# A change to a kernel

A Trainium2 kernel in raw Bass. Each change is traced through the code before it is run; then its result is given, and at the end why.

## The inputs

From the reference program:

~~~python
kernel_name = 'mk_macaron_d1_jaxref_r8_326379'
_drawn_inputs = setup_inputs
def setup_inputs(seed: int=0):
    np.random.seed(seed)
    _w = jnp.asarray
    def _L0_attn_setup():
        import jax, jax.numpy as jnp
        import numpy as np
        H = 16
        G = 4
        MAX_POS = 128
        key = jax.random.key(seed)
        ks = jax.random.split(key, 6)
        B, T, D = (8, 128, 128)
        hd = D // H
        s = 0.02
        return {'x': jax.random.normal(ks[0], (B, T, D), jnp.float32), 'Wq': jax.random.normal(ks[1], (D, D), jnp.float32) * s, 'Wk': jax.random.normal(ks[2], (hd * G, D), jnp.float32) * s, 'Wv': jax.random.normal(ks[3], (hd * G, D), jnp.float32) * s, 'Wo': jax.random.normal(ks[4], (D, D), jnp.float32) * s, 'E': jax.random.normal(ks[5], (2 * MAX_POS - 1, hd), jnp.float32) * s}
    _L0_attn_in = _L0_attn_setup()
    def _L0_ffn_setup():
        import jax, jax.numpy as jnp
        import numpy as np
        D_MODEL = 128
        M = 64
        INNER = 16
        key = jax.random.key(seed)
        ks = jax.random.split(key, 9)
        def init(k, shape, fan_in):
            bound = 1.0 / np.sqrt(fan_in)
            return jax.random.uniform(k, shape, jnp.float32, -bound, bound)
        x = jax.random.normal(ks[0], (16, 512, D_MODEL), dtype=jnp.float32)
        Win = init(ks[1], (D_MODEL, M), D_MODEL)
        bin_ = init(ks[2], (M,), D_MODEL)
        W1 = init(ks[3], (M, INNER), 1)
        b1 = init(ks[4], (M, INNER), 1)
        W2 = init(ks[5], (M, INNER), INNER)
        b2 = init(ks[6], (M,), INNER)
        Wout = init(ks[7], (M, D_MODEL), M)
        bout = init(ks[8], (D_MODEL,), M)
        return {'x': x, 'Win': Win, 'bin_': bin_, 'W1': W1, 'b1': b1, 'W2': W2, 'b2': b2, 'Wout': Wout, 'bout': bout}
    _L0_ffn_in = _L0_ffn_setup()
    _d = {'L0_attn_x': _L0_attn_in['x'], 'L0_attn_Wq': _L0_attn_in['Wq'], 'L0_attn_Wk': _L0_attn_in['Wk'], 'L0_attn_Wv': _L0_attn_in['Wv'], 'L0_attn_Wo': _L0_attn_in['Wo'], 'L0_attn_E': _L0_attn_in['E'], 'L0_ffn_Win': _L0_ffn_in['Win'], 'L0_ffn_bin_': _L0_ffn_in['bin_'], 'L0_ffn_W1': _L0_ffn_in['W1'], 'L0_ffn_b1': _L0_ffn_in['b1'], 'L0_ffn_W2': _L0_ffn_in['W2'], 'L0_ffn_b2': _L0_ffn_in['b2'], 'L0_ffn_Wout': _L0_ffn_in['Wout'], 'L0_ffn_bout': _L0_ffn_in['bout']}
    _x0 = _d['L0_attn_x']
    _d['L0_attn_x'] = jax.random.normal(jax.random.fold_in(jax.random.key(seed), 1), (2, 1024, 128), dtype=_x0.dtype)
    del _x0
    return _d
def setup_inputs(seed=0):
    import zlib
    import numpy as np
    out = dict(_drawn_inputs(seed))
    spreads = {}
    factors = {'L0_attn_Wq': 8.0,
     'L0_attn_Wk': 8.0,
     'L0_attn_Wv': 8.0,
     'L0_attn_Wo': 8.0,
     'L0_attn_E': 8.0,
     'L0_ffn_bin_': 8.0}
    for name, (base, spread) in spreads.items():
        noise = np.random.default_rng([zlib.crc32(name.encode()), seed]).standard_normal(out[name].shape)
        drawn = base * np.exp(spread * noise) if base else spread * noise
        out[name] = jnp.asarray(drawn.astype(out[name].dtype))
    for name, factor in factors.items():
        out[name] = (out[name] * factor).astype(out[name].dtype)
    return out
~~~

## The kernel

This version passes the check below. Parts that the changes do not touch are left out, as marked.

~~~python
from contextlib import ExitStack
import concourse.bass as bass
from concourse import mybir
F32 = mybir.dt.float32
BF16 = mybir.dt.bfloat16
ALU = mybir.AluOpType
ACT = mybir.ActivationFunctionType
AX_X = mybir.AxisListType.X
P = 128
B, T, D = 2, 1024, 128
H, G, HD = 16, 4, 8
REACH = 127
NE = 2 * REACH + 1
M, INNER = 64, 16
EPS = 1e-5
NT = B * T // P
QT = T // P
UNITS = B * H // 2
SETS = 4
BANK = 512
# ... lines 21 to 31 stand in the diff
SLOTS = UNITS * QT
BODY = SETS * QT
LOOP_FROM = QT
LOOPS = (SLOTS - Q_LEAD - LOOP_FROM) // BODY
# ... lines 36 to 52 left out
def slot_no(at, times=1, plus=0):
    return at[0] * (BODY * times) + (at[1] * times + plus)
def unit_no(at, times=1, plus=0):
    return at[0] * (SETS * times) + (at[1] // QT * times + plus)
def key_tile(at):
# ... lines 58 to 76 stand in the diff
        ident = sb("ident", [P, P], F32)
# ... lines 78 to 102 stand in the diff
        k_set = sb("k_set", [P, SETS, 2, T], BF16)
        v_set = sb("v_set", [P, SETS, QT, 32], F32)
        qe_stage = sb("qe_stage", [P, 2, QT, QEW], F32)
# ... lines 106 to 117 left out
        def part(cols, dt=F32):
            words = cols if dt == F32 else cols // 2
# ... lines 120 to 156 stand in the diff
        var_ready = sem("var_ready")
        rstd_ready = sem("rstd_ready")
# ... lines 159 to 162 left out
        x_biased_ready = sem("x_biased_ready")
        s_in_psum = sem("s_in_psum")
# ... lines 165 to 175 stand in the diff
        k_in_psum = sem("k_in_psum")
        v_in_psum = sem("v_in_psum")
# ... lines 178 to 189 stand in the diff
        bias_loaded = [sem(f"bias_loaded{h}") for h in range(2)]
        q_last_ready = sem("q_last_ready")
# ... lines 192 to 200 left out
        st_ready = sem("st_ready")
# ... lines 202 to 211 left out
        x2_ready = sem("x2_ready")
        out_stored = sem("out_stored")
        pool_passed = sem("pool_passed")
# ... lines 215 to 278 stand in the diff
                v = ap[bass.ds(u, 1)]
                if len(v.shape) == 3:
                    return v.rearrange("o a b -> (o a) b")
                return v.rearrange("o a b c -> (o a) b c")
            def store_and_skew(u, s, h):
                sp.wait_ge(qe_staged, 8 * u + 4 * h + 4)
                hold(sp, sp_passed)
                wait(sp, bias_loaded[h], 16 * u)
                hold(sp, sp_passed)
                z = 2 * s + h
                dst = qe_dram[z, P:P + T * QEW].rearrange("(t p w) -> p t w", p=P, w=QEW)
                sp.dma_start(dst, qe_stage[:, h, :, :]).then_inc(qe_stored[h], 16)
                sp.wait_ge(qe_stored[h], 16 * u + 16)
                hold(sp, sp_passed)
                wait(sp, st_ready, 4 * QT * (u - SETS + 1))
                hold(sp, sp_passed)
                src = bass.AP(qe_dram.tensor, z * SLOT + P - 1, [[QEW - 1, P], [P * QEW, QT], [1, WIN]])
                sp.dma_start(bias[:, s, h, :, :], src).then_inc(bias_loaded[h], 16)
            def max_rows(u, s):
                sp.wait_ge(max_step, 5 * u + 5)
                hold(sp, sp_passed)
                for h in range(2):
                    for i in range(3):
                        row = HB * h + KS + i
# ... lines 303 to 323 stand in the diff
            sp.wait_ge(out_stored, 64)
        @block.gpsimd
        def _(pool):
            pool.memset(ident[:], 0.0).then_inc(ident_zero, 1)
            pool.wait_ge(ident_zero, 1)
            pool.affine_select(out=ident[:], in_=ident[:], compare_op=ALU.not_equal, fill=1.0, base=0,
# ... lines 330 to 370 stand in the diff
                hold(pool, pool_passed)
                pool.tensor_copy(q_last[:, h, :], qe_stage[:, h, :, NE - 1:NE].rearrange("p t o -> p (t o)")
                                 ).then_inc(q_last_ready, 1)
            def fix(u, s, h):
# ... lines 375 to 382 left out
                last = q_last[:, h, :].rearrange("p (t o) -> p t o", o=1).broadcast_to([P, QT, P])
# ... lines 384 to 388 left out
            def step(i, j, static):
                if within(static, 2, UNITS):
                    keep_last(i + 2, 1)
                    fix(i + 2, (j + 2) % SETS, 1)
                if within(static, 3, UNITS):
                    keep_last(i + 3, 0)
                    fix(i + 3, (j + 3) % SETS, 0)
            for i in range(-3, 1):
                step(i, i % SETS, i)
            with pool.Fori(0, LOOPS) as turn:
                for j in range(SETS):
# ... lines 400 to 411 stand in the diff
                for c in (0, 2):
                    act.wait_ge(xnt_in_psum, 4 * f + c + 1)
# ... lines 414 to 437 stand in the diff
                wait(act, qe_stored[h], unit_no(at, 16))
                wait(act, q_last_ready, unit_no(at, 2, h - 1))
                act.copy(qe_stage[:, h, 2 * pair:2 * pair + 2, :].rearrange("p t w -> p (t w)"),
                         ps[:, MISC, :]).then_inc(qe_staged, 1)
            def slot(at, static):
                if within(static, 0):
                    for t in range(4):
                        act.wait_ge(st_ready, slot_no(at, 4, t + 1))
# ... lines 446 to 452 left out
            for c in (0, 2):
                act.wait_ge(at_in_psum, c + 1)
                act.copy(xn_t[:, c * BANK:(c + 1) * BANK], ps[:, c, :]).then_inc(at_by_act, 1)
            xn_t_copy(2)
            ffn(1)
# ... lines 458 to 477 stand in the diff
                    dve.bn_aggr(mean_var[:, t, :], stats[:, t, :]).then_inc(mean_ready, 1)
                dve.wait_ge(mean_ready, NT * (f + 1))
                dve.tensor_scalar(var_eps, mean_var[:, :, 1:2].rearrange("p t o -> p (t o)"), EPS, None,
                                  ALU.add).then_inc(var_ready, 1)
                dve.wait_ge(rstd_ready, f + 1)
                for t in range(NT):
                    dve.tensor_scalar(xn[:, t, :], src[:, t, :], mean_var[:, t, 0:1], rstd[:, t:t + 1],
                                      ALU.subtract, ALU.mult).then_inc(xn_ready, 1)
                for c in (1, 3):
                    dve.wait_ge(xnt_in_psum, 4 * f + c + 1)
# ... lines 488 to 509 stand in the diff
                    dve.scalar_tensor_tensor(out=dst[:, 4 * c:4 * c + 4, :].rearrange("p t d -> p (t d)"),
# ... lines 511 to 527 stand in the diff
                dve.tensor_copy(q_split[:, 0, cols], q32[:, cols]).then_inc(q_split_step, 1)
                dve.wait_ge(q_split_step, 5 * b + 1)
                dve.tensor_tensor(q_rest[:, cols], q32[:, cols], q_split[:, 0, cols],
                                  ALU.subtract).then_inc(q_split_step, 1)
                dve.wait_ge(q_split_step, 5 * b + 2)
                dve.tensor_copy(q_split[:, 1, cols], q_rest[:, cols]).then_inc(q_split_step, 1)
                dve.wait_ge(q_split_step, 5 * b + 3)
                dve.tensor_tensor(q32[:, cols], q_rest[:, cols], q_split[:, 1, cols],
                                  ALU.subtract).then_inc(q_split_step, 1)
                dve.wait_ge(q_split_step, 5 * b + 4)
# ... lines 538 to 596 left out
            def slot(at, static):
                if key_tile(at) == 1 and within(static, -QT):
                    copy_out(ahead(at, -QT))
                s_at = ahead(at, S_LEAD)
# ... lines 601 to 611 left out
            for c in (1, 3):
                dve.wait_ge(at_in_psum, c + 1)
                dve.tensor_copy(xn_t[:, c * BANK:(c + 1) * BANK], ps[:, c, :]).then_inc(at_by_dve, 1)
            for c in range(4):
# ... lines 616 to 622 stand in the diff
        def _(pe):
            def transposes(f):
                for c in range(4):
                    for t in range(4 * c, 4 * c + 4):
                        pe.wait_ge(xn_ready, NT * f + t + 1)
                        last = pe.transpose(ps[:, c, P * (t % 4):P * (t % 4) + P], xn[:, t, :], ident[:])
                    last.then_inc(xnt_in_psum, 1)
                pe.wait_ge(xnt_by_act, 2 * f + 2)
                pe.wait_ge(xnt_by_dve, 2 * f + 2)
            def ffn(f):
# ... lines 633 to 652 stand in the diff
                                     g_t[rows, P * (t % QT):P * (t % QT) + P], wout[rows, :], start=True, stop=True)
                    if t % 4 == 3:
# ... lines 655 to 682 stand in the diff
                    last = pe.matmul(ps[:, MISC, QEW * i:QEW * i + QEW], q_set[:, s, h, P * qt:P * qt + P],
                                     e_rows[:], start=True, stop=True)
                last.then_inc(qe_in_psum, 1)
            def scores(at, which):
# ... lines 687 to 693 left out
                while i < QT:
# ... lines 695 to 699 left out
                    last = pe.matmul(ps[:, S_BANK + 2 * which + i // 4, P * (i % 4):P * (i % 4 + n)],
# ... lines 701 to 745 left out
            def slot(at, static):
                kt = key_tile(at)
                s_at = ahead(at, S_LEAD)
# ... lines 749 to 757 left out
                if kt == 1 and within(static, -QT):
                    misc_free(at, static)
# ... lines 760 to 766 stand in the diff
                if within(static, -1):
                    weigh(ahead(at, -1))
                if within(static, 0):
# ... lines 770 to 779 left out
            pe.wait_ge(attn_ready, 2 * UNITS + 2)
            for c in range(4):
                for t in range(4 * c, 4 * c + 4):
                    b, qt = t // QT, t % QT
                    last = pe.transpose(ps[:, c, P * (t % 4):P * (t % 4) + P],
                                        attn[:, b, qt, :], ident[:])
                last.then_inc(at_in_psum, 1)
# ... lines 787 to 793 stand in the diff
            transposes(2)
            ffn(1)
def kernel(L0_attn_x, L0_attn_Wq, L0_attn_Wk, L0_attn_Wv, L0_attn_Wo, L0_attn_E, L0_ffn_Win, L0_ffn_bin_,
           L0_ffn_W1, L0_ffn_b1, L0_ffn_W2, L0_ffn_b2, L0_ffn_Wout, L0_ffn_bout):
    import numpy as np
    import concourse.bacc as bacc
# ... lines 800 to 820 stand in the diff
    feeds, args = {}, []
    for name, a in arrays.items():
        a = np.ascontiguousarray(a)
# ... lines 824 to 829 left out
~~~

## The check

Each version is built for the chip and then run in the instruction-level simulator with its race detector on. The run must end, and the outputs must be finite and agree with the reference within bounds. A version can fail by a data race, a semaphore race, a deadlock, NaN or inf, wrong values, a read of memory that it has not written, or a refusal by the build. The simulator fills memory that was never written with NaN and refuses most reads of bytes that still belong to an earlier tile.

## Change 1, to the kernel above

~~~diff
--- before.py
+++ after.py
@@ -21,11 +21,16 @@
 WIN = 3 * P
 QEW = 256
 SLOT = P + T * QEW + P
-Q_PART = (0, 0, 1, 0, 2, 1)
-K_PART = (0, 1, 0, 2, 0, 1)
+Q_PART = (0, 0, 0, 1, 1, 2)
+K_PART = (0, 1, 2, 0, 1, 0)
 KS = HD * len(Q_PART)
 KM = KS + 3
+QD = 3 * HD + 3
 HB = 64
+PE_UNITS, ACT_UNITS = 8, 4
+OWN_UNITS = INNER - PE_UNITS - ACT_UNITS
+ACT_ORDER = (0, 8, 1, 2, 9, 3, 4, 10, 5, 6, 11, 7)
+assert sorted(ACT_ORDER) == list(range(PE_UNITS + ACT_UNITS)) and OWN_UNITS == ACT_UNITS
 S_LEAD = 12
 M_LEAD = S_LEAD - 8
 Q_LEAD = 20
@@ -58,19 +63,18 @@
     return at[1] % QT
 def set_of(at):
     return at[1] // QT % SETS
-def loads_of(at):
-    return at[0] * 80 + 80 * (at[1] // BODY + 1)
+def loads_of(at, loads):
+    return at[0] * (16 * loads) + 16 * loads * (at[1] // BODY + 1)
 def within(static, lead, count=SLOTS):
     return static is None or 0 <= static + lead < count
-def macaron_attention(nc, x, Wq_t, Wk_t, Wv_t, Wo_t, E_t, k_shift, Win, b_in, W1, b1, W2, b2,
-                      Wout, b_out, out):
+def macaron_attention(nc, x, w_rows, w_channels, E_t, e_masks, k_shift, b_out, out):
     with ExitStack() as ctx:
         def sb(name, shape, dt):
             return ctx.enter_context(nc.sbuf_tensor(name, shape, dt))
         def sem(name):
             return ctx.enter_context(nc.semaphore(name))
-        q_rows = nc.dram_tensor("q_rows", [UNITS, 2, KM, T], BF16, kind="Internal").ap()
-        k_rows = nc.dram_tensor("k_rows", [B * G, KS, 2, T], BF16, kind="Internal").ap()
+        q_parts = nc.dram_tensor("q_parts", [2 * UNITS, QD, T], BF16, kind="Internal").ap()
+        k_parts = nc.dram_tensor("k_parts", [B, 2 * G, 3 * HD, T], BF16, kind="Internal").ap()
         qe_dram = nc.dram_tensor("qe_dram", [SETS * 2, SLOT], F32, kind="Internal").ap()
         ps = ctx.enter_context(nc.psum_tensor("ps", [P, 8, BANK], F32))
         MISC, OUT_BANK, T_BANK, S_BANK = 0, 1, 2, 4
@@ -78,25 +82,19 @@
         x1 = sb("x1", [P, NT, D], F32)
         attn = sb("attn", [P, B, QT, D], F32)
         v_all = sb("v_all", [P, B, G, QT, 32], F32)
-        wq = sb("wq", [P, D], F32)
-        wk = sb("wk", [P, 2, G * HD], F32)
-        wv = sb("wv", [P, G * HD], F32)
-        wo = sb("wo", [P, D], F32)
+        w_row = sb("w_row", [P, M + D + 3 * G * HD + D], F32)
+        at_q, at_k, at_v, at_o = M, M + D, M + D + 2 * G * HD, M + D + 3 * G * HD
+        win, wq, wk = w_row[:, 0:M], w_row[:, at_q:at_k], w_row[:, at_k:at_v]
+        wv, wo = w_row[:, at_v:at_o], w_row[:, at_o:at_o + D]
+        w_chan = sb("w_chan", [P, 3 * INNER + 2 + D], F32)
+        bin_c, w1_c, b1_c = w_chan[:, 0:1], w_chan[:, 1:1 + INNER], w_chan[:, 1 + INNER:1 + 2 * INNER]
+        w2_c = w_chan[:, 1 + 2 * INNER:1 + 3 * INNER]
+        b2_c, wout = w_chan[:, 1 + 3 * INNER:2 + 3 * INNER], w_chan[:, 2 + 3 * INNER:]
         kshift = sb("kshift", [2 * G * HD, 1], F32)
-        win = sb("win", [P, M], F32)
-        bin_c = sb("bin_c", [P, 1], F32)
-        w1_c = sb("w1_c", [P, INNER], F32)
-        b1_c = sb("b1_c", [P, INNER], F32)
-        w2_c = sb("w2_c", [P, INNER], F32)
-        b2_c = sb("b2_c", [P, 1], F32)
-        wout = sb("wout", [P, D], F32)
         bout = sb("bout", [P, D], F32)
         minus_half = sb("minus_half", [P, NT], F32)
         zeros = sb("zeros", [2 * SETS, P], F32)
-        e_rev = sb("e_rev", [HD, QEW], F32)
-        e_rel = sb("e_rel", [HD, QEW], F32)
-        e_rest = sb("e_rest", [HD, 2, QEW], F32)
-        e_part = sb("e_part", [HD, 3, QEW], BF16)
+        e_mask = sb("e_mask", [P, 3], F32)
         e_rows = sb("e_rows", [P, QEW], BF16)
         bias = sb("bias", [P, SETS, 2, QT, WIN], F32)
         q_set = sb("q_set", [P, SETS, 2, T], BF16)
@@ -120,37 +118,47 @@
             v = room[:, used[0]:used[0] + words]
             used[0] += words
             return v if dt == F32 else v.bitcast(dt)
+        w2_diag = part(PE_UNITS * P).rearrange("p (j n) -> p j n", j=PE_UNITS)
         x_in = part(NT * D).rearrange("p (t d) -> p t d", t=NT)
         xn = part(NT * D).rearrange("p (t d) -> p t d", t=NT)
         xn_t = part(NT * D)
         x_biased = part(NT * D).rearrange("p (t d) -> p t d", t=NT)
         s_t = part(T)
-        h_pre = part(T)
         hidden = part(4 * T).rearrange("p (j t) -> p j t", j=4)
-        g_t = part(T)
         stats = part(NT * 6).rearrange("p (t s) -> p t s", t=NT)
         mean_var = part(NT * 2).rearrange("p (t s) -> p t s", t=NT)
         var_eps = part(NT)
         rstd = part(NT)
-        w2_diag = part(INNER * P).rearrange("p (j n) -> p j n", j=INNER)
         hidden_flat = hidden.rearrange("p j t -> p (j t)")
         q_rest = x_in.rearrange("p t d -> p (t d)")
         k_rest = hidden_flat[0:2 * G * HD, 0:NT * D]
         q32 = hidden_flat[:, NT * D:2 * NT * D]
         k32 = x_biased.rearrange("p t d -> p (t d)")[0:2 * G * HD, :]
         q_split = part(3 * NT * D, BF16).rearrange("p (s t) -> p s t", s=3)
-        k_split = part(3 * NT * D, BF16)[0:2 * G * HD, :].rearrange("p (s t) -> p s t", s=3)
+        k_split_full = part(3 * NT * D, BF16)
+        k_split = k_split_full[0:2 * G * HD, :].rearrange("p (s t) -> p s t", s=3)
+        q_split_words = q_split.rearrange("p s t -> p (s t)").bitcast(F32)
+        hidden_dve = q_split_words[:, 0:2 * T].rearrange("p (j t) -> p j t", j=2)
+        hidden_own = q_split_words[:, 2 * T:3 * T]
+        k_split_words = k_split_full.bitcast(F32)
+        h_pre, g_sum, g_t = (k_split_words[:, T * i:T * i + T] for i in range(3))
+        e_rev, e_rel, e_rest, e_low = part(QEW), part(QEW), part(QEW), part(QEW)
+        e_part = part(3 * QEW, BF16).rearrange("p (s w) -> p s w", s=3)
         assert used[0] <= SETS * 2 * QT * WIN
-        x_loaded = sem("x_loaded")
-        weights_loaded = sem("weights_loaded")
+        x_loaded = [sem(f"x_loaded{c}") for c in range(2)]
+        rows_loaded = sem("rows_loaded")
+        channels_loaded = sem("channels_loaded")
+        e_loaded = sem("e_loaded")
         bout_loaded = sem("bout_loaded")
         ident_zero = sem("ident_zero")
         ident_ready = sem("ident_ready")
         consts_ready = sem("consts_ready")
+        q_cleared = sem("q_cleared")
+        k_ones = sem("k_ones")
         diag_ready = sem("diag_ready")
         bout_halved = sem("bout_halved")
         e_step = sem("e_step")
-        e_placed = sem("e_placed")
+        e_ready = sem("e_ready")
         pads_written = sem("pads_written")
         stats_ready = sem("stats_ready")
         mean_ready = sem("mean_ready")
@@ -165,11 +173,11 @@
         s_by_act = sem("s_by_act")
         s_by_dve = sem("s_by_dve")
         h_by_act = sem("h_by_act")
-        h_pre_ready = sem("h_pre_ready")
-        h_by_dve = sem("h_by_dve")
         h_used = sem("h_used")
-        g_by_act = sem("g_by_act")
-        g_by_dve = sem("g_by_dve")
+        h_for_dve = sem("h_for_dve")
+        own_step = sem("own_step")
+        g_step = sem("g_step")
+        g_ready = sem("g_ready")
         y_in_psum = sem("y_in_psum")
         x_new = sem("x_new")
         q_in_psum = sem("q_in_psum")
@@ -178,12 +186,14 @@
         q_scaled = sem("q_scaled")
         k_shifted = sem("k_shifted")
         q_split_step = sem("q_split_step")
-        k_split_step = sem("k_split_step")
+        k_split_by_act = sem("k_split_by_act")
+        k_split_by_pool = sem("k_split_by_pool")
         v_cleared = sem("v_cleared")
         v_ready = sem("v_ready")
         q_stored = sem("q_stored")
         k_stored = sem("k_stored")
-        unit_loaded = [sem(f"unit_loaded{s}") for s in range(SETS)]
+        q_loaded = [sem(f"q_loaded{s}") for s in range(SETS)]
+        kv_loaded = [sem(f"kv_loaded{s}") for s in range(SETS)]
         qe_in_psum = sem("qe_in_psum")
         qe_staged = sem("qe_staged")
         qe_stored = [sem(f"qe_stored{h}") for h in range(2)]
@@ -215,64 +225,60 @@
         sp_passed = sem("sp_passed")
         x_dram = x.rearrange("(t p) d -> p t d", p=P)
         out_dram = out.rearrange("(t p) d -> p t d", p=P)
-        WEIGHTS = 20
+        Q_LOADS, KV_LOADS = 6, 7
         block = ctx.enter_context(nc.Block())
         def near_tiles(qt):
             return [kt for kt in (qt - 1, qt, qt + 1) if 0 <= kt < QT]
         @block.sync
         def _(sp):
             for c in range(2):
-                sp.dma_start(x_in[:, 8 * c:8 * c + 8, :], x_dram[:, 8 * c:8 * c + 8, :]).then_inc(x_loaded, 16)
-            for dst, src in ((win[:], Win), (wq[:], Wq_t), (wk[:, 0, :], Wk_t), (wk[:, 1, :], Wk_t),
-                             (wv[:], Wv_t), (wo[:], Wo_t), (kshift[:], k_shift), (e_rev[:, 0:NE], E_t)):
-                sp.dma_start(dst, src).then_inc(weights_loaded, 16)
-            for h in range(B):
-                rows = slice(M * h, M * h + M)
-                for dst, src in ((bin_c, b_in), (w1_c, W1), (b1_c, b1), (w2_c, W2), (b2_c, b2), (wout, Wout)):
-                    sp.dma_start(dst[rows, :], src).then_inc(weights_loaded, 16)
-            sp.dma_start(bout[:], b_out.partition_broadcast(P)).then_inc(bout_loaded, 16)
-            sp.wait_ge(consts_ready, 5)
+                sp.dma_start(x_in[:, 8 * c:8 * c + 8, :], x_dram[:, 8 * c:8 * c + 8, :]).then_inc(x_loaded[c], 16)
+            sp.wait_ge(consts_ready, 2)
             sp.dma_start(qe_dram[:, 0:P], zeros[:]).then_inc(pads_written, 16)
             sp.dma_start(qe_dram[:, SLOT - P:SLOT], zeros[:]).then_inc(pads_written, 16)
-            sp.dma_start(q_rows[:, :, KS:KM, :].rearrange("u h r t -> (u h) (r t)"),
+            sp.wait_ge(q_cleared, 1)
+            sp.dma_start(q_parts[:, 3 * HD:QD, :].rearrange("u r t -> u (r t)"),
                          q_set[0:2 * UNITS, :, :, :].rearrange("p s h t -> p (s h t)")[:, 0:3 * T]
                          ).then_inc(pads_written, 16)
-            sp.wait_ge(e_step, 6)
-            sp.wait_ge(consts_ready, 5)
-            for base in (0, HB):
-                for r, k in enumerate(K_PART):
-                    sp.dma_start(e_rows[base + HD * r:base + HD * r + HD, :], e_part[:, k, :]).then_inc(e_placed, 16)
-            for b in range(B):
-                for r in range(len(Q_PART)):
-                    for v in range(2):
-                        if v == 0 and r == 0:
-                            sp.wait_ge(k_split_step, 5 * b + 5)
-                        sp.dma_start(k_rows[b * G:(b + 1) * G, HD * r:HD * r + HD, v, :],
-                                     k_split[v * G * HD:(v + 1) * G * HD, K_PART[r], b * T:(b + 1) * T]
-                                     ).then_inc(k_stored, 16)
-                for r in range(len(Q_PART)):
-                    if r == 0:
-                        sp.wait_ge(q_split_step, 5 * b + 5)
-                    dst = q_rows[b * QT:(b + 1) * QT, :, HD * r:HD * r + HD, :].rearrange("u h d t -> (u h) d t")
-                    sp.dma_start(dst, q_split[:, Q_PART[r], b * T:(b + 1) * T]).then_inc(q_stored, 16)
-            sp.wait_ge(k_stored, 16 * 2 * B * len(K_PART))
-            sp.wait_ge(q_stored, 16 * B * len(Q_PART))
-            sp.wait_ge(pads_written, 48)
-            sp.wait_ge(v_ready, NT)
-            def load_unit(u, s, k):
+            def store_q(b):
+                sp.wait_ge(q_split_step, 5 * b + 5)
+                for i in range(3):
+                    dst = q_parts[b * H:(b + 1) * H, HD * i:HD * i + HD, :]
+                    sp.dma_start(dst, q_split[:, i, b * T:(b + 1) * T]).then_inc(q_stored, 16)
+            def store_k(b):
+                sp.wait_ge(k_split_by_act, 3 * b + 3)
+                for i in range(3):
+                    dst = k_parts[b, :, HD * i:HD * i + HD, :]
+                    sp.dma_start(dst, k_split[:, i, b * T:(b + 1) * T]).then_inc(k_stored, 16)
+            def load_q(u, s):
                 wait(sp, pv_done, QT * (u - SETS) + QT)
                 hold(sp, sp_passed)
-                uk = u // 2 if isinstance(u, int) else k
                 for h in range(2):
-                    rows = slice(HB * h, HB * h + KS)
-                    sp.dma_start(q_set[HB * h:HB * h + KM, s, h, :], one(q_rows[:, h], u)).then_inc(unit_loaded[s], 16)
-                    sp.dma_start(k_set[rows, s, :, :], one(k_rows, uk)).then_inc(unit_loaded[s], 16)
+                    for i, r in enumerate((0, 3, 5)):
+                        times = Q_PART.count(i)
+                        end = QD if i == 2 else HD * i + HD
+                        src = one(q_parts.rearrange("(u h) r t -> u h r t", h=2)[:, h, HD * i:end, :], u)
+                        rows = HB * h + HD * r
+                        if times > 1:
+                            src = src.rearrange("(o d) t -> o d t", o=1).broadcast_to([times, HD, T])
+                        sp.dma_start(q_set[rows:rows + times * (end - HD * i), s, h, :], src).then_inc(q_loaded[s], 16)
+            def load_kv(uk, s):
+                for h in range(2):
+                    for r, n in ((0, 3), (3, 2), (5, 1)):
+                        b, g = (uk // G, uk % G)
+                        if isinstance(uk, int):
+                            src = k_parts[b].rearrange("(v g) r t -> g r v t", g=G)[g, 0:HD * n]
+                        else:
+                            src = k_parts[bass.ds(b, 1)].rearrange("o (v g) r t -> (o g) r v t", g=G)
+                            src = src[bass.ds(g, 1), 0:HD * n].rearrange("o r v t -> (o r) v t")
+                        rows = HB * h + HD * r
+                        sp.dma_start(k_set[rows:rows + HD * n, s, :, :], src).then_inc(kv_loaded[s], 16)
                 v_by_unit = v_all[:].rearrange("p b g k c -> p (b g) (k c)")
                 src = v_by_unit[:, uk, :] if isinstance(uk, int) else v_by_unit[:, bass.ds(uk, 1), :]
                 dst = v_set[:, s, :, :].rearrange("p k c -> p (k c)")
                 if not isinstance(uk, int):
                     dst = v_set[:, s:s + 1, :, :].rearrange("p s k c -> p s (k c)")
-                sp.dma_start(dst, src).then_inc(unit_loaded[s], 16)
+                sp.dma_start(dst, src).then_inc(kv_loaded[s], 16)
             def one(ap, u):
                 if isinstance(u, int):
                     return ap[u]
@@ -303,21 +309,39 @@
                         sp.dma_start(q_set[row:row + 1, s, h, :],
                                      neg_part[QT * h:QT * h + QT, i, :]).then_inc(max_rows_placed, 16)
             def step(i, j, static, uk):
-                if within(static, 3, UNITS):
-                    load_unit(i + 3, (j + 3) % SETS, uk)
+                if within(static, 3, UNITS) and static != -2:
+                    load_q(i + 3, (j + 3) % SETS)
+                    load_kv(uk, (j + 3) % SETS)
                 if within(static, 2, UNITS):
                     store_and_skew(i + 2, (j + 2) % SETS, 1)
                 if within(static, 1, UNITS):
                     max_rows(i + 1, (j + 1) % SETS)
                 if within(static, 3, UNITS):
                     store_and_skew(i + 3, (j + 3) % SETS, 0)
-            for i in range(-3, 1):
-                step(i, i % SETS, i, None)
+            sp.wait_ge(k_ones, 1)
+            store_q(0)
+            sp.wait_ge(q_stored, 48)
+            sp.wait_ge(pads_written, 48)
+            load_q(0, 0)
+            store_k(0)
+            sp.wait_ge(k_stored, 48)
+            sp.wait_ge(v_ready, NT)
+            load_kv(0, 0)
+            store_and_skew(0, 0, 0)
+            load_q(1, 1)
+            load_kv(0, 1)
+            store_q(1)
+            store_k(1)
+            step(-2, -2 % SETS, -2, None)
+            for i in range(-1, 1):
+                step(i, i % SETS, i, (i + 3) // 2)
+            sp.wait_ge(q_stored, 96)
+            sp.wait_ge(k_stored, 96)
             with sp.Fori(0, LOOPS) as turn:
                 for j in range(SETS):
                     step(turn * SETS + (1 + j), (1 + j) % SETS, None, turn * 2 + (2 + j // 2))
             for i in range(1 + LOOPS * SETS, UNITS):
-                step(i, i % SETS, i, None)
+                step(i, i % SETS, i, (i + 3) // 2)
             for c in range(4):
                 sp.wait_ge(x_new, 4 + c + 1)
                 sp.dma_start(out_dram[:, 4 * c:4 * c + 4, :], xn[:, 4 * c:4 * c + 4, :]).then_inc(out_stored, 16)
@@ -330,41 +354,35 @@
                                pattern=[[-1, P]], channel_multiplier=1).then_inc(ident_ready, 1)
             pool.memset(minus_half[:], -0.5).then_inc(consts_ready, 1)
             pool.memset(zeros[:], 0.0).then_inc(consts_ready, 1)
-            pool.memset(e_rows[:], 0.0).then_inc(consts_ready, 1)
-            pool.memset(k_set[:], 1.0).then_inc(consts_ready, 1)
-            pool.memset(q_set[:], 0.0).then_inc(consts_ready, 1)
+            def rstd_of(f):
+                pool.wait_ge(var_ready, f + 1)
+                pool.tensor_tensor(rstd, var_eps, minus_half[:], ALU.pow).then_inc(rstd_ready, 1)
+            def diagonals():
+                for j in range(PE_UNITS):
+                    pool.tensor_scalar(w2_diag[:, j, :], ident[:], w2_c[:, j:j + 1], None, ALU.mult).then_inc(diag_ready, 1)
+            def x_biased_of(src):
+                bout_all = bout[:].rearrange("p (o d) -> p o d", o=1).broadcast_to([P, NT, D])
+                pool.tensor_tensor(x_biased, src, bout_all, ALU.add).then_inc(x_biased_ready, 1)
+            pool.wait_ge(consts_ready, 2)
+            rstd_of(0)
+            pool.wait_ge(channels_loaded, 16)
+            pool.wait_ge(ident_ready, 1)
+            diagonals()
+            pool.wait_ge(bout_loaded, 16)
+            pool.tensor_scalar(bout[:], bout[:], 0.5, None, ALU.mult).then_inc(bout_halved, 1)
+            pool.wait_ge(bout_halved, 1)
+            x_biased_of(x_in)
             pool.memset(v_all[:], 0.0).then_inc(v_cleared, 1)
             pool.wait_ge(v_cleared, 1)
             pool.memset(v_all[:, :, :, :, HD:HD + 1], 1.0).then_inc(v_cleared, 1)
-            pool.wait_ge(bout_loaded, 16)
-            pool.tensor_scalar(bout[:], bout[:], 0.5, None, ALU.mult).then_inc(bout_halved, 1)
-            pool.wait_ge(bout_halved, 1)
-            pool.wait_ge(x_loaded, 32)
-            bout_all = bout[:].rearrange("p (o d) -> p o d", o=1).broadcast_to([P, NT, D])
-            def rstd_of(f):
-                pool.wait_ge(var_ready, f + 1)
-                pool.tensor_tensor(rstd, var_eps, minus_half[:], ALU.pow).then_inc(rstd_ready, 1)
-            pool.tensor_tensor(x_biased, x_in, bout_all, ALU.add).then_inc(x_biased_ready, 1)
-            rstd_of(0)
-            pool.wait_ge(weights_loaded, 16 * WEIGHTS)
-            pool.wait_ge(ident_ready, 1)
-            for j in range(INNER):
-                pool.tensor_scalar(w2_diag[:, j, :], ident[:], w2_c[:, j:j + 1], None, ALU.mult).then_inc(diag_ready, 1)
+            pool.memset(k_set[:], 1.0).then_inc(k_ones, 1)
             rstd_of(1)
             for b in range(B):
                 cols = slice(b * T, (b + 1) * T)
-                kr = k_rest[:, cols]
-                kk = k32[:, cols]
-                pool.wait_ge(k_shifted, b + 1)
-                pool.tensor_copy(k_split[:, 0, cols], kk).then_inc(k_split_step, 1)
-                pool.wait_ge(k_split_step, 5 * b + 1)
-                pool.tensor_tensor(kr, kk, k_split[:, 0, cols], ALU.subtract).then_inc(k_split_step, 1)
-                pool.wait_ge(k_split_step, 5 * b + 2)
-                pool.tensor_copy(k_split[:, 1, cols], kr).then_inc(k_split_step, 1)
-                pool.wait_ge(k_split_step, 5 * b + 3)
-                pool.tensor_tensor(kk, kr, k_split[:, 1, cols], ALU.subtract).then_inc(k_split_step, 1)
-                pool.wait_ge(k_split_step, 5 * b + 4)
-                pool.tensor_copy(k_split[:, 2, cols], kk).then_inc(k_split_step, 1)
+                for i, (dst, src) in enumerate(((k_rest, k32), (k32, k_rest))):
+                    pool.wait_ge(k_split_by_act, 3 * b + i + 1)
+                    pool.tensor_tensor(dst[:, cols], src[:, cols], k_split[:, i, cols],
+                                       ALU.subtract).then_inc(k_split_by_pool, 1)
             def keep_last(u, h):
                 pool.wait_ge(qe_staged, 8 * u + 4 * h + 4)
                 wait(pool, bias_fixing, 2 * (2 * (u - 1) + h + 1))
@@ -400,12 +418,10 @@
                     step(turn * SETS + (1 + j), (1 + j) % SETS, None)
             for i in range(1 + LOOPS * SETS, UNITS):
                 step(i, i % SETS, i)
-            pool.wait_ge(st_ready, 4 * SLOTS)
-            for j in range(INNER):
-                pool.tensor_scalar(w2_diag[:, j, :], ident[:], w2_c[:, j:j + 1], None, ALU.mult).then_inc(diag_ready, 1)
-            pool.wait_ge(x2_ready, 4)
-            pool.tensor_tensor(x_biased, x1[:], bout_all, ALU.add).then_inc(x_biased_ready, 1)
+            pool.wait_ge(st_ready, 4 * QT * (UNITS - SETS + 1))
+            diagonals()
             rstd_of(2)
+            x_biased_of(x1[:])
         @block.scalar
         def _(act):
             def xn_t_copy(f):
@@ -414,24 +430,47 @@
                     act.copy(xn_t[:, c * BANK:(c + 1) * BANK], ps[:, c, :]).then_inc(xnt_by_act, 1)
             def ffn(f):
                 act.wait_ge(s_in_psum, f + 1)
-                act.activation(s_t[:, 0:BANK], ps[:, 4, :], ACT.Identity, bias=bin_c[:, 0:1]).then_inc(s_by_act, 1)
+                act.activation(s_t[:, 0:BANK], ps[:, 4, :], ACT.Identity, bias=bin_c).then_inc(s_by_act, 1)
                 act.wait_ge(s_by_act, f + 1)
                 act.wait_ge(s_by_dve, f + 1)
-                for j in range(0, INNER, 2):
-                    n = INNER * f + j
-                    if n >= 4:
-                        act.wait_ge(h_used, n - 3)
-                    act.activation(hidden[:, j % 4, :], s_t, ACT.Relu, bias=b1_c[:, j:j + 1],
-                                   scale=w1_c[:, j:j + 1]).then_inc(h_by_act, 1)
-                act.wait_ge(h_used, INNER * (f + 1))
-                act.activation(g_t[:, 0:BANK], ps[:, 6, :], ACT.Identity, bias=b2_c[:, 0:1]).then_inc(g_by_act, 1)
-            act.wait_ge(weights_loaded, 16 * WEIGHTS)
+                for j in ACT_ORDER:
+                    if j < PE_UNITS:
+                        if PE_UNITS * f + j >= 4:
+                            act.wait_ge(h_used, PE_UNITS * f + j - 3)
+                        dst, done = hidden[:, j % 4, :], h_by_act
+                    else:
+                        n = ACT_UNITS * f + j - PE_UNITS
+                        if n >= 2:
+                            act.wait_ge(g_step, 2 * (n - 1))
+                        dst, done = hidden_dve[:, j % 2, :], h_for_dve
+                    act.activation(dst, s_t, ACT.Relu, bias=b1_c[:, j:j + 1], scale=w1_c[:, j:j + 1]).then_inc(done, 1)
+            act.dma_start(w_row[:], w_rows).then_inc(rows_loaded, 16)
+            act.dma_start(w_chan[:], w_channels).then_inc(channels_loaded, 16)
+            act.dma_start(bout[:], b_out.partition_broadcast(P)).then_inc(bout_loaded, 16)
+            act.dma_start(e_rev[:, 0:NE], E_t).then_inc(e_loaded, 16)
+            act.dma_start(e_mask[:], e_masks).then_inc(e_loaded, 16)
+            act.dma_start(kshift[:], k_shift).then_inc(e_loaded, 16)
+            act.wait_ge(channels_loaded, 16)
             xn_t_copy(0)
             ffn(0)
             xn_t_copy(1)
-            for c in range(4):
-                act.wait_ge(q_in_psum, c + 1)
-                act.mul(q32[:, c * BANK:(c + 1) * BANK], ps[:, c, :], (1.0 / HD) ** 0.5).then_inc(q_scaled, 1)
+            act.wait_ge(e_loaded, 48)
+            for b in range(B):
+                for c in (2 * b, 2 * b + 1):
+                    act.wait_ge(q_in_psum, c + 1)
+                    act.mul(q32[:, c * BANK:(c + 1) * BANK], ps[:, c, :], (1.0 / HD) ** 0.5).then_inc(q_scaled, 1)
+                for c in (2 * b, 2 * b + 1):
+                    act.wait_ge(k_in_psum, c + 1)
+                    act.activation(k32[:, c * BANK:(c + 1) * BANK], ps[0:2 * G * HD, 4 + c, :], ACT.Identity,
+                                   bias=kshift[:, 0:1]).then_inc(k_shifted, 1)
+            for b in range(B):
+                cols = slice(b * T, (b + 1) * T)
+                for i, src in enumerate((k32, k_rest, k32)):
+                    if i == 0:
+                        act.wait_ge(k_shifted, 2 * b + 2)
+                    else:
+                        act.wait_ge(k_split_by_pool, 2 * b + i)
+                    act.copy(k_split[:, i, cols], src[:, cols]).then_inc(k_split_by_act, 1)
             def stage_qe(at):
                 h, pair = key_tile(at) // 4, key_tile(at) % 4
                 act.wait_ge(qe_in_psum, slot_no(at, 1, 1))
@@ -458,20 +497,15 @@
         @block.vector
         def _(dve):
             dve.memset(o_recip[:], 1.0).then_inc(attn_ready, 2)
-            dve.wait_ge(weights_loaded, 16 * WEIGHTS)
-            dve.tensor_copy(e_rev[:, NE:QEW], e_rev[:, NE - 1:NE]).then_inc(e_step, 1)
-            dve.wait_ge(e_step, 1)
-            dve.tensor_scalar(e_rel[:], e_rev[:], e_rev[:, 0:1], None, ALU.subtract).then_inc(e_step, 1)
-            dve.wait_ge(e_step, 2)
-            dve.tensor_copy(e_part[:, 0, :], e_rel[:]).then_inc(e_step, 1)
-            dve.wait_ge(e_step, 3)
-            dve.tensor_tensor(e_rest[:, 0, :], e_rel[:], e_part[:, 0, :], ALU.subtract).then_inc(e_step, 1)
-            dve.wait_ge(e_step, 4)
-            dve.tensor_copy(e_part[:, 1, :], e_rest[:, 0, :]).then_inc(e_step, 1)
-            dve.wait_ge(e_step, 5)
-            dve.tensor_tensor(e_part[:, 2, :], e_rest[:, 0, :], e_part[:, 1, :], ALU.subtract).then_inc(e_step, 1)
+            dve.memset(q_set[:], 0.0).then_inc(q_cleared, 1)
             def layer_norm(f, src):
                 for t in range(NT):
+                    if f == 0 and t % QT == 0:
+                        dve.wait_ge(x_loaded[t // QT], 16)
+                    if f == 1 and t % 4 == 0:
+                        dve.wait_ge(x_new, t // 4 + 1)
+                    if f == 2 and t % 4 == 0:
+                        dve.wait_ge(x2_ready, t // 4 + 1)
                     dve.bn_stats(stats[:, t, :], src[:, t, :]).then_inc(stats_ready, 1)
                 for t in range(NT):
                     dve.wait_ge(stats_ready, NT * f + t + 1)
@@ -488,22 +522,36 @@
                     dve.tensor_copy(xn_t[:, c * BANK:(c + 1) * BANK], ps[:, c, :]).then_inc(xnt_by_dve, 1)
             def ffn(f, dst):
                 dve.wait_ge(s_in_psum, f + 1)
-                dve.tensor_scalar(s_t[:, BANK:T], ps[:, 5, :], bin_c[:, 0:1], None, ALU.add).then_inc(s_by_dve, 1)
+                dve.tensor_scalar(s_t[:, BANK:T], ps[:, 5, :], bin_c, None, ALU.add).then_inc(s_by_dve, 1)
                 dve.wait_ge(s_by_act, f + 1)
                 dve.wait_ge(s_by_dve, f + 1)
-                for j in range(1, INNER, 2):
-                    n = INNER * f + j
-                    odd = n // 2
-                    if odd:
-                        dve.wait_ge(h_by_dve, odd)
+                for i in range(OWN_UNITS):
+                    j, n = PE_UNITS + ACT_UNITS + i, OWN_UNITS * f + i
+                    if n:
+                        dve.wait_ge(own_step, 2 * n)
                     dve.tensor_scalar(h_pre, s_t, w1_c[:, j:j + 1], b1_c[:, j:j + 1], ALU.mult,
-                                      ALU.add).then_inc(h_pre_ready, 1)
-                    dve.wait_ge(h_pre_ready, odd + 1)
-                    if n >= 4:
-                        dve.wait_ge(h_used, n - 3)
-                    dve.tensor_scalar(hidden[:, j % 4, :], h_pre, 0.0, None, ALU.max).then_inc(h_by_dve, 1)
-                dve.wait_ge(h_used, INNER * (f + 1))
-                dve.tensor_scalar(g_t[:, BANK:T], ps[:, 7, :], b2_c[:, 0:1], None, ALU.add).then_inc(g_by_dve, 1)
+                                      ALU.add).then_inc(own_step, 1)
+                    dve.wait_ge(own_step, 2 * n + 1)
+                    if n:
+                        dve.wait_ge(g_step, 2 * n)
+                    dve.tensor_scalar(hidden_own, h_pre, 0.0, None, ALU.max).then_inc(own_step, 1)
+                    dve.wait_ge(own_step, 2 * n + 2)
+                    if i == 0:
+                        dve.tensor_scalar(g_sum, hidden_own, w2_c[:, j:j + 1], None, ALU.mult).then_inc(g_step, 1)
+                    else:
+                        dve.scalar_tensor_tensor(out=g_sum, in0=hidden_own, scalar=w2_c[:, j:j + 1], in1=g_sum,
+                                                 op0=ALU.mult, op1=ALU.add).then_inc(g_step, 1)
+                    j = PE_UNITS + i
+                    dve.wait_ge(h_for_dve, n + 1)
+                    dve.wait_ge(g_step, 2 * n + 1)
+                    dve.scalar_tensor_tensor(out=g_sum, in0=hidden_dve[:, j % 2, :], scalar=w2_c[:, j:j + 1], in1=g_sum,
+                                             op0=ALU.mult, op1=ALU.add).then_inc(g_step, 1)
+                dve.wait_ge(h_used, PE_UNITS * (f + 1))
+                dve.wait_ge(g_step, 2 * OWN_UNITS * (f + 1))
+                for c in range(2):
+                    cols = slice(c * BANK, (c + 1) * BANK)
+                    dve.scalar_tensor_tensor(out=g_t[:, cols], in0=ps[:, 6 + c, :], scalar=b2_c, in1=g_sum[:, cols],
+                                             op0=ALU.add, op1=ALU.add).then_inc(g_ready, 1)
                 dve.wait_ge(x_biased_ready, f + 1)
                 for c in range(4):
                     dve.wait_ge(y_in_psum, 4 * f + c + 1)
@@ -511,17 +559,28 @@
                                              in0=ps[:, c, :], scalar=0.5,
                                              in1=x_biased[:, 4 * c:4 * c + 4, :].rearrange("p t d -> p (t d)"),
                                              op0=ALU.mult, op1=ALU.add).then_inc(x_new, 1)
-            dve.wait_ge(x_loaded, 32)
             layer_norm(0, x_in)
+            dve.wait_ge(channels_loaded, 16)
             ffn(0, x1)
-            dve.wait_ge(x_new, 4)
             layer_norm(1, x1)
-            for b in range(B):
-                for c in (2 * b, 2 * b + 1):
-                    dve.wait_ge(k_in_psum, c + 1)
-                    last = dve.tensor_scalar(k32[:, c * BANK:(c + 1) * BANK], ps[0:2 * G * HD, 4 + c, :],
-                                             kshift[:, 0:1], None, ALU.add)
-                last.then_inc(k_shifted, 1)
+            dve.wait_ge(e_loaded, 48)
+            dve.tensor_copy(e_rev[:, NE:QEW], e_rev[:, NE - 1:NE]).then_inc(e_step, 1)
+            dve.wait_ge(e_step, 1)
+            dve.tensor_scalar(e_rel, e_rev, e_rev[:, 0:1], None, ALU.subtract).then_inc(e_step, 1)
+            dve.wait_ge(e_step, 2)
+            dve.tensor_copy(e_part[:, 0, :], e_rel).then_inc(e_step, 1)
+            dve.wait_ge(e_step, 3)
+            dve.tensor_tensor(e_rest, e_rel, e_part[:, 0, :], ALU.subtract).then_inc(e_step, 1)
+            dve.wait_ge(e_step, 4)
+            dve.tensor_copy(e_part[:, 1, :], e_rest).then_inc(e_step, 1)
+            dve.wait_ge(e_step, 5)
+            dve.tensor_tensor(e_part[:, 2, :], e_rest, e_part[:, 1, :], ALU.subtract).then_inc(e_step, 1)
+            dve.wait_ge(e_step, 6)
+            dve.tensor_scalar(e_rows[:], e_part[:, 0, :], e_mask[:, 0:1], None, ALU.mult).then_inc(e_ready, 1)
+            for i in (1, 2):
+                dve.wait_ge(e_ready, i)
+                dve.scalar_tensor_tensor(out=e_rows[:], in0=e_part[:, i, :], scalar=e_mask[:, i:i + 1], in1=e_rows[:],
+                                         op0=ALU.mult, op1=ALU.add).then_inc(e_ready, 1)
             for b in range(B):
                 cols = slice(b * T, (b + 1) * T)
                 dve.wait_ge(q_scaled, 2 * b + 2)
@@ -616,7 +675,6 @@
                 dve.wait_ge(proj_in_psum, c + 1)
                 cols = x1[:, 4 * c:4 * c + 4, :].rearrange("p t d -> p (t d)")
                 dve.tensor_tensor(cols, ps[:, 4 + c, :], cols, ALU.add).then_inc(x2_ready, 1)
-            dve.wait_ge(x2_ready, 4)
             layer_norm(2, x1[:])
             ffn(1, xn)
         @block.tensor
@@ -633,20 +691,16 @@
                 for b in range(B):
                     for c in range(2):
                         cols = slice(b * T + c * BANK, b * T + (c + 1) * BANK)
-                        last = pe.matmul(ps[M * b:M * b + M, 4 + c, :], win[:], xn_t[:, cols], start=True, stop=True)
+                        last = pe.matmul(ps[M * b:M * b + M, 4 + c, :], win, xn_t[:, cols], start=True, stop=True)
                 last.then_inc(s_in_psum, 1)
-                pe.wait_ge(diag_ready, INNER * (f + 1))
-                for j in range(INNER):
-                    if j % 2 == 0:
-                        pe.wait_ge(h_by_act, INNER // 2 * f + j // 2 + 1)
-                    else:
-                        pe.wait_ge(h_by_dve, INNER // 2 * f + j // 2 + 1)
+                pe.wait_ge(diag_ready, PE_UNITS * (f + 1))
+                for j in range(PE_UNITS):
+                    pe.wait_ge(h_by_act, PE_UNITS * f + j + 1)
                     for c in range(2):
                         last = pe.matmul(ps[:, 6 + c, :], w2_diag[:, j, :], hidden[:, j % 4, c * BANK:(c + 1) * BANK],
-                                         start=(j == 0), stop=(j == INNER - 1))
+                                         start=(j == 0), stop=(j == PE_UNITS - 1))
                     last.then_inc(h_used, 1)
-                pe.wait_ge(g_by_act, f + 1)
-                pe.wait_ge(g_by_dve, f + 1)
+                pe.wait_ge(g_ready, 2 * f + 2)
                 for t in range(NT):
                     rows = slice(M * (t // QT), M * (t // QT) + M)
                     last = pe.matmul(ps[:, t // 4, P * (t % 4):P * (t % 4) + P],
@@ -655,28 +709,28 @@
                         last.then_inc(y_in_psum, 1)
             pe.wait_ge(ident_ready, 1)
             transposes(0)
-            pe.wait_ge(weights_loaded, 16 * WEIGHTS)
+            pe.wait_ge(rows_loaded, 16)
+            pe.wait_ge(channels_loaded, 16)
             ffn(0)
             pe.wait_ge(x_new, 4)
             transposes(1)
             for c in range(4):
                 cols = slice(c * BANK, (c + 1) * BANK)
-                pe.matmul(ps[:, c, :], wq[:], xn_t[:, cols], start=True, stop=True).then_inc(q_in_psum, 1)
-                pe.matmul(ps[0:2 * G * HD, 4 + c, :], wk[:].rearrange("p v c -> p (v c)"), xn_t[:, cols],
+                pe.matmul(ps[:, c, :], wq, xn_t[:, cols], start=True, stop=True).then_inc(q_in_psum, 1)
+                pe.matmul(ps[0:2 * G * HD, 4 + c, :], wk, xn_t[:, cols],
                           start=True, stop=True).then_inc(k_in_psum, 1)
             pe.wait_ge(q_scaled, 1)
             for t in range(NT):
-                last = pe.matmul(ps[:, MISC, 32 * t:32 * t + 32], xn_t[:, P * t:P * t + P], wv[:], start=True, stop=True)
+                last = pe.matmul(ps[:, MISC, 32 * t:32 * t + 32], xn_t[:, P * t:P * t + P], wv, start=True, stop=True)
             last.then_inc(v_in_psum, 1)
             pe.wait_ge(q_scaled, 4)
-            pe.wait_ge(k_shifted, 2)
+            pe.wait_ge(k_shifted, 4)
             pe.wait_ge(v_ready, NT)
-            pe.wait_ge(e_placed, 16 * 2 * len(K_PART))
-            pe.wait_ge(consts_ready, 5)
+            pe.wait_ge(e_ready, 3)
             def qe(at):
                 s, h, pair = set_of(at), key_tile(at) // 4, key_tile(at) % 4
                 if key_tile(at) == 0:
-                    pe.wait_ge(unit_loaded[s], loads_of(at))
+                    pe.wait_ge(q_loaded[s], loads_of(at, Q_LOADS))
                 wait(pe, qe_staged, slot_no(at))
                 for i in range(2):
                     qt = 2 * pair + i
@@ -760,7 +814,7 @@
                     outputs_to_rows(ahead(at, -QT))
                 if within(static, S_LEAD):
                     if key_tile(s_at) == 0:
-                        pe.wait_ge(unit_loaded[set_of(s_at)], loads_of(s_at))
+                        pe.wait_ge(kv_loaded[set_of(s_at)], loads_of(s_at, KV_LOADS))
                     scores(s_at, 0)
                 if within(static, 0):
                     exponents(at, 2)
@@ -787,7 +841,7 @@
             pe.wait_ge(at_by_act, 2)
             pe.wait_ge(at_by_dve, 2)
             for t in range(NT):
-                last = pe.matmul(ps[:, 4 + t // 4, P * (t % 4):P * (t % 4) + P], xn_t[:, P * t:P * t + P], wo[:],
+                last = pe.matmul(ps[:, 4 + t // 4, P * (t % 4):P * (t % 4) + P], xn_t[:, P * t:P * t + P], wo,
                                  start=True, stop=True)
                 if t % 4 == 3:
                     last.then_inc(proj_in_psum, 1)
@@ -800,21 +854,21 @@
     from concourse import mybir as my
     from concourse.bass_utils import run_bass_kernel_spmd
     E = np.asarray(L0_attn_E)
+    win, wq, wk, wv, wo = (np.asarray(L0_ffn_Win), np.asarray(L0_attn_Wq).T, np.asarray(L0_attn_Wk).T,
+                           np.asarray(L0_attn_Wv).T, np.asarray(L0_attn_Wo).T)
+    channels = np.concatenate([np.asarray(L0_ffn_bin_)[:, None], L0_ffn_W1, L0_ffn_b1, L0_ffn_W2,
+                               np.asarray(L0_ffn_b2)[:, None], L0_ffn_Wout], axis=1)
+    masks = np.zeros((P, 3), np.float32)
+    for base in (0, HB):
+        for r, k in enumerate(K_PART):
+            masks[base + HD * r:base + HD * r + HD, k] = 1.0
     arrays = {
         "x": np.asarray(L0_attn_x).reshape(B * T, D),
-        "Wq_t": np.asarray(L0_attn_Wq).T,
-        "Wk_t": np.asarray(L0_attn_Wk).T,
-        "Wv_t": np.asarray(L0_attn_Wv).T,
-        "Wo_t": np.asarray(L0_attn_Wo).T,
-        "E_t": E[::-1].T,
+        "w_rows": np.concatenate([win, wq, wk, wk, wv, wo], axis=1),
+        "w_channels": np.concatenate([channels, channels], axis=0),
+        "E_t": np.tile(E[::-1].T, (P // HD, 1)),
+        "e_masks": masks,
         "k_shift": np.concatenate([np.tile(E[NE - 1], G), np.tile(E[0], G)])[:, None],
-        "Win": L0_ffn_Win,
-        "b_in": np.asarray(L0_ffn_bin_)[:, None],
-        "W1": L0_ffn_W1,
-        "b1": L0_ffn_b1,
-        "W2": L0_ffn_W2,
-        "b2": np.asarray(L0_ffn_b2)[:, None],
-        "Wout": L0_ffn_Wout,
         "b_out": L0_ffn_bout,
     }
     nc = bacc.Bacc("TRN2", target_bir_lowering=False, num_devices=1)
~~~

### Trace

1. Hunks in order.
- Constants: new `Q_PART`, `K_PART`, `QD=27`, a unit split of 8 PE, 4 ACT and 4 own.
- DRAM: `q_parts`, `k_parts`.
- SBUF: packed `w_row`, `w_chan`; new `e_mask`.
- Room carve: `w2_diag` goes first and shrinks; `hidden_dve` and `hidden_own` alias `q_split`; `h_pre`, `g_sum`, `g_t` alias `k_split`; the e buffers move into the room.
- Semaphores: split and renamed.
- SP: stores split by batch, new `load_q`/`load_kv`, a reordered prologue.
- Pool: work reordered, half of the k split.
- ACT: weight DMAs, 12 Relu units, k shift, k split.
- DVE: own units and `g_sum`, e rows by mask.
- PE: 8 diagonal matmuls, new waits.
- Host: packed arrays.

2. Part pairing. q rows are 0,0,0,1,1,2 and k rows are 0,1,2,0,1,0, so the pairs are every (q,k) with sum at most 2, as before. `load_q` writes 3×8 rows at 0, 2×8 at 24 and 11 at 40 (8 of part 2 plus three zero rows 48..50). That is 51 = `KM`. `load_kv` writes 24, 16 and 8 rows at 0, 24 and 40. Six and seven DMAs match `Q_LOADS, KV_LOADS = 6, 7`, so a unit is worth 96 and 112.

3. Does the unit index agree? `uk` for unit i+3 is (i+3)//2; in the loop i = 4·turn+1+j, giving 2·turn+2+j//2, which is printed. `k_parts` row v·G+g matches `k_split` row v·32+8g+d. The dynamic form uses `uk // G`, `uk % G` and `"o (v g) r t -> (o g) r v t"`, a merge of a size-one dim with g. The Trainium skill does not say whether the builder takes it; a residual risk.

4. Host packing. `w_row` columns are 64, 128, 64, 32, 128 against win, wq, wk, wk, wv, wo. `w_chan` is 1+16+16+16+1+128 = 178. Both agree. E tiled 16 times gives 128 rows; `e_mask` puts part `K_PART[r]` on each block, and multiplying by 1 or 0 is exact. The three `e_rows` passes are chained by `e_ready` 1, 2, 3.

5. ffn counters. ACT unit 8+k goes to `hidden_dve[:, k%2]`; for n=2 it needs `g_step` 2, reached after unit 8 is consumed; for n=3 it needs 4. DVE i=0: `own_step` 1, 2, `g_step` 1, then `h_for_dve` 1, `g_step` 2. For the last, n=7: `g_step` 14 before, 16 after, and the final wait is 2·4·2=16. PE j=4 needs `h_by_act` 5; ACT j=4 needs `h_used` 1. No cycle appears. `g_ready` reaches 2 and 4, as PE waits.

6. k split. b=0: ACT copy → 1, Pool waits 1 and writes `k_rest`; ACT waits pool 1, copy → 2; Pool waits 2 and rewrites `k32`; ACT waits 2, copy → 3. b=1: Pool waits 4 and 5, ACT waits 3 and 4. SP waits 3 and 6. Closed.

7. Dropped waits. Pool's `x_biased_of(x_in)` no longer waits for x, but `rstd_of(0)` waits `var_ready` 1, which follows DVE's reads behind both `x_loaded` waits. For f=2, `var_ready` 3 follows all four `x2_ready`. `sp.wait_ge(q_cleared, 1)` precedes the pad store and every q load; `sp.wait_ge(k_ones, 1)` precedes every k load.

8. Can Pool rewrite `w2_diag` early? It occupies words 0..1023, inside bias set 0. The wait is `4 * QT * (UNITS - SETS + 1)` = 416, thirteen units; unit 12 is the last on set 0. That closes it by the same count by which SP reuses a set.

9. Now the room against the bias writes. Word offsets: `w2_diag` 0, `x_in` 1024, `xn` 3072, `xn_t` 5120, `x_biased` 7168, `s_t` 9216, `hidden` 10240, `stats` 14336, `mean_var` 14432, `var_eps` 14464, `rstd` 14480, `q_split` 14496, `k_split` 17568, e buffers 20640, `e_part` 21664, end 22048. The limit is 24576. `bias[:, s, h]` is 3072 words at 6144s+3072h.

10. Which room data is still live when the first skew lands? Previously SP waited for every `k_stored` and `q_stored` before any unit. Now `store_and_skew(0, 0, 0)` comes first and writes words 0..3071, over `q_rest` (1024..3071). It follows `qe_staged` 4, behind PE's waits `v_ready` NT and `e_ready` 3. Whether DVE's v copies follow the q split of batch 1 is in left-out lines; no finding is taken there. `k32` (7168..9215) meets bias set 1 in step -2, after SP's `k_split_by_act` 6. Closed.

11. Next the stores of batch 1: `store_q(1)` and `store_k(1)` are issued with no completion wait, followed by `step(-2, ...)` and steps -1 and 0. Only afterwards come `sp.wait_ge(q_stored, 96)` and `sp.wait_ge(k_stored, 96)`. In step -1, `store_and_skew(2, 2, 0)` writes `bias[:, 2, 0]`, words 12288..15359. The batch 1 half of `q_split` part 0 is words 14496+512 = 15008..15519. Words 15008..15359 are therefore read by a store DMA and written by a later DMA, on all 128 partitions.

12. Does a wait lie between? Step -1's waits are `pv_done` (negative count), `qe_staged`, `bias_loaded[h]`, `qe_stored[h]`, `max_step` and `st_ready`. None is raised by the batch 1 stores. Units 0 to 2 read batch 0, so no load needs them either. Printed waits on `q_stored` are 48 and 96 only.

13. Does the queue order them? Both are on SP. The Trainium skill (DMA: Bandwidth & Descriptors) says completion is not FIFO per issuing engine, nothing orders DMAs across the 16 engines, and only the completion semaphore gives order. The store's split over engines (by a 16-head outer dim) differs from the skew's partition split, so one engine's read-before-write property does not cover it either.

14. The fault repeats. In step 0, `store_and_skew(2, 2, 1)` writes 15360..18431 over the rest of `q_split` and over `k_split` part 0 of batch 1 (18080..18591), and `store_and_skew(3, 3, 0)` writes 18432..21503 over later `k_split` parts. All precede the 96 waits.

15. Would values differ? In time the stores were probably issued long before the skew, so the data may well be right; a detector that works by ordering would still report the pair.

16. Weighing. The arithmetic, counters and packing agree; nothing points to a deadlock. The fault met first is the unordered pair of a batch 1 `q_split` store read and the bias set 2 skew write over the shared words, on every schedule. Doubts remain: the detector may treat one SP queue as ordered, and the dynamic `(o g)` rearrange could be refused. The forecast is a data race.

Verdict before the run: it fails with a data race (chance of passing: 36 in 100).

### Result

The version passed the check.

## Why change 1 passed

A near version failed with a data race:

~~~text
RaceCondition: Single-core race (core 0)
READ(minus_half) without proper synchronization with prior op WRITE(minus_half) which is Pool instruction #8, but this READ is only synchronized with Pool instructions through #5.
Prior Instruction I-674 :  PL Memset out=[dt.float32@minus_half_set:[[16, 128], [1, 16]]] mode=Const constant=3204448256  update:S[consts_ready]++1
Current Instruction I-677 :  PL TensorTensor wait:S[var_ready]>=1 out=[dt.float32@bias_set+14480:[[24576, 128], [1, 16]]] in=[dt.float32@bias_set+14464:[[24576, 128], [1, 16]], dt.float32@minus_half_set:[[16, 128], [1, 16]]] op=AluOpType.pow  update:S[rstd_ready]++1
~~~

From that version to this one:

~~~diff
--- before.py
+++ after.py
@@ -364,4 +364,5 @@
                 bout_all = bout[:].rearrange("p (o d) -> p o d", o=1).broadcast_to([P, NT, D])
                 pool.tensor_tensor(x_biased, src, bout_all, ALU.add).then_inc(x_biased_ready, 1)
+            pool.wait_ge(consts_ready, 2)
             rstd_of(0)
             pool.wait_ge(channels_loaded, 16)
~~~

The easiest place to break was Pool's first rsqrt. The change moves `rstd_of(0)` ahead of Pool's `v_cleared` and `bout_halved` waits, and it reads `minus_half`, written by a memset two Pool compute instructions earlier. The message states the rule: the READ of `minus_half` was "only synchronized with Pool instructions through #5", while the memset is #8. `var_ready` orders DVE's work and says nothing of that memset. The added `pool.wait_ge(consts_ready, 2)` closes it, since only the `minus_half` and `zeros` memsets raise that semaphore, once each. In the old kernel the later `pool.wait_ge(bout_halved, 1)` stood between memset and read and likely covered it. Whether the near version would read stale data on a chip is not run.

The feared overwrite of `q_split` and `k_split` is also ordered. Before each skew that overwrites them stands `sp.wait_ge(qe_stored[h], 16 * u + 16)`, for a DMA issued on SP after the batch 1 stores. Its two access patterns lead with 128 partitions, so it uses all 16 engines. By the DMA page each engine's increment lands only after that engine's earlier writes, so the full count means that the earlier stores have landed. How the checker itself orders them is not printed.

The trace in hindsight. Step 12 went wrong. It lists `qe_stored[h]` among the waits and dismisses it because "None is raised by the batch 1 stores". A wait on a later DMA of the same queue was assumed to prove nothing. Step 13 quoted that completion is not FIFO, but that warning concerns a later DMA on fewer engines. Here `dst` and `qe_stage` both lead with 128, so k is 16 and every engine the stores could use is covered; the differing partition split does not matter. Steps 14 and 16 inherit the error: the pairs named there are ordered the same way, so the passing version has no such fault. Step 15 is false too: it held that a detector that works by ordering would still report the pair, and the run's detector reported none.

Step 7 stopped at `rstd_of(0)` but checked only x. It never asked who orders `minus_half[:]`, the one operand at risk, nor named the printed `pool.wait_ge(consts_ready, 2)`. The rearrange doubted in step 3 built. The room offsets of step 9 recount, and 14464 and 14480 match the message.

To carry over. When an instruction moves earlier on its engine, check each operand for a wait that it used to inherit, same-engine constants included. Before calling two DMAs on one HWDGE queue unordered, look for a full-count wait on a later 16-engine DMA of that queue between them.
